# Attention output projection moved from split three-pass F32R operands to plain fp32 matmuls, with its weight staging, evacuation and semaphores

A Trainium2 kernel in raw Bass, reviewed for correctness before it was run.

## The reference

~~~python
import numpy as np
import jax
import jax.numpy as jnp
def _softmax(x, axis=-1):
    return jax.nn.softmax(x, axis=axis)
def _gelu(x):
    return jax.nn.gelu(x, approximate=True)
def _silu(x):
    return jax.nn.silu(x)
def _sigmoid(x):
    return jax.nn.sigmoid(x)
def _layernorm(x, axis=-1, eps=1e-05):
    m = jnp.mean(x, axis=axis, keepdims=True)
    v = jnp.var(x, axis=axis, keepdims=True)
    return (x - m) / jnp.sqrt(v + eps)
def _scatter_add(tgt, idx, src, axis=0):
    return tgt.at[idx].add(src)
def _segment_sum(src, seg, n):
    return jax.ops.segment_sum(src, seg, n)
kernel_name = 'mk_adaln_d1_jaxref_r4_bb4f68'
def setup_inputs(seed: int=0):
    np.random.seed(seed)
    _w = jnp.asarray
    def _L0_attn_setup():
        import jax, jax.numpy as jnp
        import numpy as np
        B, N, D = (2, 2048, 256)
        H, Dh = (16, 64)
        P = H * Dh
        EPS = 1e-06
        DECAY_BIAS_SHIFT = 2.0
        def _elu_plus_one(x):
            return jax.nn.elu(x) + 1.0
        def _ssd_scan(q, k, v, a, eps):
            qT = jnp.moveaxis(q, 2, 0)
            kT = jnp.moveaxis(k, 2, 0)
            vT = jnp.moveaxis(v, 2, 0)
            aT = jnp.moveaxis(a, 2, 0)
            Bb, Hh, _, Dk = q.shape
            Dv = v.shape[-1]
            S0 = jnp.zeros((Bb, Hh, Dk, Dv), q.dtype)
            z0 = jnp.zeros((Bb, Hh, Dk), q.dtype)
            def step(carry, inp):
                S, z = carry
                qt, kt, vt, at = inp
                S = at[..., None, None] * S + kt[..., :, None] * vt[..., None, :]
                z = at[..., None] * z + kt
                num = jnp.einsum('bhk,bhkv->bhv', qt, S)
                den = jnp.einsum('bhk,bhk->bh', qt, z) + eps
                return ((S, z), num / den[..., None])
            _, outT = jax.lax.scan(step, (S0, z0), (qT, kT, vT, aT))
            return jnp.moveaxis(outT, 0, 2)
        key = jax.random.key(seed)
        ks = jax.random.split(key, 7)
        s_in = 1.0 / np.sqrt(D)
        s_out = 1.0 / np.sqrt(P)
        return {'x': jax.random.normal(ks[0], (B, N, D), jnp.float32), 'Wq': jax.random.normal(ks[1], (D, P), jnp.float32) * s_in, 'Wk': jax.random.normal(ks[2], (D, P), jnp.float32) * s_in, 'Wv': jax.random.normal(ks[3], (D, P), jnp.float32) * s_in, 'Wo': jax.random.normal(ks[4], (P, D), jnp.float32) * s_out, 'Wa': jax.random.normal(ks[5], (D, H), jnp.float32) * s_in, 'ba': jnp.zeros((H,), jnp.float32)}
    _L0_attn_in = _L0_attn_setup()
    def _L0_ffn_setup():
        import jax, jax.numpy as jnp
        import numpy as np
        B, S, D, E, K = (4, 512, 256, 8, 2)
        EPS, W_THRES, TEMP = (0.0001, 0.1, 1.0)
        key = jax.random.key(seed)
        k1, k2, k3, k4, k5 = jax.random.split(key, 5)
        x = jax.random.normal(k1, (B, S, D), dtype=jnp.float32)
        gate_W = jax.random.normal(k2, (D, E), dtype=jnp.float32) * 0.02
        gate_b = jnp.zeros((E,), dtype=jnp.float32)
        expert_W = jax.random.normal(k3, (E, D, D), dtype=jnp.float32) * 0.02
        expert_b = jnp.zeros((E, D), dtype=jnp.float32)
        return {'x': x, 'gate_W': gate_W, 'gate_b': gate_b, 'expert_W': expert_W, 'expert_b': expert_b}
    _L0_ffn_in = _L0_ffn_setup()
    _L0_c = _w((lambda *s: np.random.randn(*s).astype(np.float32) * 0.05)(8, 256))
    _L0_wmod = _w((lambda *s: np.random.randn(*s).astype(np.float32) * 0.05)(256, 6 * 256) * 256 ** (-0.5))
    _d = {'L0_attn_x': _L0_attn_in['x'], 'L0_attn_Wq': _L0_attn_in['Wq'], 'L0_attn_Wk': _L0_attn_in['Wk'], 'L0_attn_Wv': _L0_attn_in['Wv'], 'L0_attn_Wo': _L0_attn_in['Wo'], 'L0_attn_Wa': _L0_attn_in['Wa'], 'L0_attn_ba': _L0_attn_in['ba'], 'L0_ffn_gate_W': _L0_ffn_in['gate_W'], 'L0_ffn_gate_b': _L0_ffn_in['gate_b'], 'L0_ffn_expert_W': _L0_ffn_in['expert_W'], 'L0_ffn_expert_b': _L0_ffn_in['expert_b'], 'L0_c': _L0_c, 'L0_wmod': _L0_wmod}
    _x0 = _d['L0_attn_x']
    _d['L0_attn_x'] = jax.random.normal(jax.random.fold_in(jax.random.key(seed), 1), (8, 2048, 256), dtype=_x0.dtype)
    del _x0
    return _d
def reference(L0_attn_x, L0_attn_Wq, L0_attn_Wk, L0_attn_Wv, L0_attn_Wo, L0_attn_Wa, L0_attn_ba, L0_ffn_gate_W, L0_ffn_gate_b, L0_ffn_expert_W, L0_ffn_expert_b, L0_c, L0_wmod):
    def _L0_attn_ref(x, Wq, Wk, Wv, Wo, Wa, ba):
        import jax, jax.numpy as jnp
        import numpy as np
        B, N, D = (2, 2048, 256)
        H, Dh = (16, 64)
        P = H * Dh
        EPS = 1e-06
        DECAY_BIAS_SHIFT = 2.0
        def _elu_plus_one(x):
            return jax.nn.elu(x) + 1.0
        def _ssd_scan(q, k, v, a, eps):
            qT = jnp.moveaxis(q, 2, 0)
            kT = jnp.moveaxis(k, 2, 0)
            vT = jnp.moveaxis(v, 2, 0)
            aT = jnp.moveaxis(a, 2, 0)
            Bb, Hh, _, Dk = q.shape
            Dv = v.shape[-1]
            S0 = jnp.zeros((Bb, Hh, Dk, Dv), q.dtype)
            z0 = jnp.zeros((Bb, Hh, Dk), q.dtype)
            def step(carry, inp):
                S, z = carry
                qt, kt, vt, at = inp
                S = at[..., None, None] * S + kt[..., :, None] * vt[..., None, :]
                z = at[..., None] * z + kt
                num = jnp.einsum('bhk,bhkv->bhv', qt, S)
                den = jnp.einsum('bhk,bhk->bh', qt, z) + eps
                return ((S, z), num / den[..., None])
            _, outT = jax.lax.scan(step, (S0, z0), (qT, kT, vT, aT))
            return jnp.moveaxis(outT, 0, 2)
        b, n, _ = x.shape
        q = (x @ Wq).reshape(b, n, H, Dh).transpose(0, 2, 1, 3)
        k = (x @ Wk).reshape(b, n, H, Dh).transpose(0, 2, 1, 3)
        v = (x @ Wv).reshape(b, n, H, Dh).transpose(0, 2, 1, 3)
        q = _elu_plus_one(q)
        k = _elu_plus_one(k)
        a = jax.nn.sigmoid(x @ Wa + ba + DECAY_BIAS_SHIFT)
        a = a.transpose(0, 2, 1)
        out = _ssd_scan(q, k, v, a, EPS)
        out = out.transpose(0, 2, 1, 3).reshape(b, n, P)
        return out @ Wo
    def _L0_ffn_ref(x, gate_W, gate_b, expert_W, expert_b):
        import jax, jax.numpy as jnp
        import numpy as np
        B, S, D, E, K = (4, 512, 256, 8, 2)
        EPS, W_THRES, TEMP = (0.0001, 0.1, 1.0)
        scores = jnp.maximum((x @ gate_W + gate_b) / TEMP, EPS)
        p = jax.nn.softmax(scores, axis=-1)
        _, topk_idx = jax.lax.top_k(p, K)
        topk_mask = jax.nn.one_hot(topk_idx, E, dtype=p.dtype).sum(-2) > 0
        w = jnp.maximum(p, W_THRES)
        w_gather = jnp.take_along_axis(w, topk_idx, axis=-1)
        total = jax.lax.stop_gradient(w_gather.sum(-1, keepdims=True))
        w = w / total
        comb = jnp.where(topk_mask, w, jnp.zeros_like(w))
        y = jnp.einsum('bsd,edf->bsef', x, expert_W) + expert_b
        out = jnp.einsum('bsef,bse->bsf', y, comb) / K
        return out
    x = L0_attn_x
    mod = (_silu(L0_c) @ L0_wmod).reshape(L0_c.shape[0], 6, 1, -1)
    sa, ca, ga, sb, cb, gb = (mod[:, 0], mod[:, 1], mod[:, 2], mod[:, 3], mod[:, 4], mod[:, 5])
    ga = (2 * (ga >= 0) - 1) * jnp.maximum(jnp.abs(ga), 0.25)
    gb = (2 * (gb >= 0) - 1) * jnp.maximum(jnp.abs(gb), 0.25)
    h = _layernorm(x, axis=-1) * (1 + ca) + sa
    x = x + ga * _L0_attn_ref(h, L0_attn_Wq, L0_attn_Wk, L0_attn_Wv, L0_attn_Wo, L0_attn_Wa, L0_attn_ba)
    h = _layernorm(x, axis=-1) * (1 + cb) + sb
    x = x + gb * _L0_ffn_ref(h, L0_ffn_gate_W, L0_ffn_gate_b, L0_ffn_expert_W, L0_ffn_expert_b)
    return x
_drawn_inputs = setup_inputs
def setup_inputs(seed=0):
    import zlib
    import numpy as np
    out = dict(_drawn_inputs(seed))
    spreads = {'L0_attn_ba': (0.0, 2.0), 'L0_ffn_gate_b': (0.0, 0.453), 'L0_ffn_expert_b': (0.0, 0.8)}
    factors = {'L0_attn_Wq': 21.962, 'L0_attn_Wk': 7.636, 'L0_attn_Wa': 3.105}
    for name, (base, spread) in spreads.items():
        noise = np.random.default_rng([zlib.crc32(name.encode()), seed]).standard_normal(out[name].shape)
        drawn = base * np.exp(spread * noise) if base else spread * noise
        out[name] = jnp.asarray(drawn.astype(out[name].dtype))
    for name, factor in factors.items():
        out[name] = (out[name] * factor).astype(out[name].dtype)
    return out
~~~

## The kernel before

This version passed the check below.

Parts that the change does not touch are left out, as marked.

~~~python
import concourse.bass as bass
from concourse import mybir
from contextlib import ExitStack
F32 = mybir.dt.float32
F32R = mybir.dt.float32r
ALU = mybir.AluOpType
ACT = mybir.ActivationFunctionType
AX_X = mybir.AxisListType.X
BATCH, SEQ, D = 8, 2048, 256
HEADS, DH = 16, 64
P_DIM = HEADS * DH
EXPERTS = 8
LN_EPS = 1e-5
DEN_EPS = 1e-6
DECAY_BIAS_SHIFT = 2.0
SCORE_EPS, W_THRES = 1e-4, 0.1
TOP_K = 2
GATE_FLOOR = 0.25
BIG = 3.0e38
CH = 128
HALF = CH // 2
SLICE = CH // 4
NCH = 4
GT = CH * NCH
NG = BATCH * SEQ // GT
GPB = SEQ // GT
KT = D // 128
PAIRS = HEADS // 2
PT = P_DIM // 128
VW = DH + 1
LO = 32
ROWS = LO + HEADS
ROWS_A = 64
# ... lines 34 to 44 left out
DENSE_JOBS = {(0, 0): ("wo", -1, 0), (0, 1): ("wo", -1, 1), (1, 0): ("v", 0, 4), (1, 1): ("v", 0, 5),
# ... lines 46 to 53 left out
def attention_steps(eng, step):
    for T in (-1, 0, 1):
        for u in range(PAIRS):
            step(T, T % 2, u)
    with eng.Fori(1, NG // 2 - 1) as i:
        for s in range(2):
            for u in range(PAIRS):
                step(i * 2 + s, s, u)
    for T in (NG - 2, NG - 1):
        for u in range(PAIRS):
            step(T, T % 2, u)
    step(NG, 0, 0)
# ... lines 66 to 75 left out
def adaln_block(nc, x, Wq, Wk, Wv, Wo, Wa, ba, gate_W, gate_b, expert_W, expert_b, c, wmod, out):
    tokens = x.rearrange("b (g c p) d -> (b g) p c d", p=CH, c=NCH)
    out_tokens = out.rearrange("b (g c p) d -> (b g) p c d", p=CH, c=NCH)
    x1_dram = nc.dram_tensor("x1_dram", [NG, CH, NCH, D], F32, kind="Internal").ap()
    gates_dram = nc.dram_tensor("gates_dram", [2, BATCH, D], F32, kind="Internal").ap()
    with ExitStack() as keep:
        mod = keep.enter_context(nc.sbuf_tensor("mod", [128, 4, KT, BATCH], F32))
        ident = keep.enter_context(nc.sbuf_tensor("ident", [128, 128], F32))
        bank = [keep.enter_context(nc.psum_tensor(f"bank{i}", [128, 512], F32)) for i in range(8)]
        attention_phase(nc, tokens, Wq, Wk, Wv, Wo, Wa, ba, c, wmod, x1_dram, gates_dram, mod, ident, bank)
        expert_phase(nc, x1_dram, gates_dram, gate_W, gate_b, expert_W, expert_b, out_tokens, mod, ident, bank)
def attention_phase(nc, tokens, Wq, Wk, Wv, Wo, Wa, ba, c, wmod, x1_dram, gates_dram, mod, ident, bank):
    with ExitStack() as ctx:
        def sb(name, shape, dt=F32):
            return ctx.enter_context(nc.sbuf_tensor(name, shape, dt))
        def sem(name):
            return ctx.enter_context(nc.semaphore(name))
        w_names = ["wq", "wk", "wv"]
        w_hi = {n: sb(n + "_hi", [128, KT, P_DIM], F32R) for n in w_names}
        w_lo = {n: sb(n + "_lo", [128, KT, P_DIM], F32R) for n in w_names}
        wo_hi, wo_lo = (sb("wo_" + h, [128, PT, D], F32R) for h in ("hi", "lo"))
        wa = sb("wa", [128, KT, HEADS])
        ba2 = sb("ba2", [128, HEADS])
        ga = sb("ga", [128, BATCH, D])
        eye4 = sb("eye4", [128, NCH, CH])
        head_sel = sb("head_sel", [ROWS, HEADS, DH], F32R)
        head_sel32 = sb("head_sel32", [ROWS, HEADS])
        zero_row = sb("zero_row", [HEADS, CH])
        bound = sb("bound", [128, NG // 2])
        neg_bound = sb("neg_bound", [128, NG // 2])
        half_neg = sb("half_neg", [128, NCH])
        silu_t = sb("silu_t", [128, KT, BATCH])
        x_in = sb("x_in", [128, NCH, D])
        x_res = sb("x_res", [128, NCH, D])
        xn = sb("xn", [128, NCH, D])
        stats = sb("stats", [128, NCH, 6])
        mean_var = sb("mean_var", [128, NCH, 2])
        var_eps = sb("var_eps", [128, NCH])
        rstd = sb("rstd", [128, NCH])
        h32 = sb("h32", [128, KT, GT])
        h_hi = [sb(f"h_hi{i}", [128, KT, GT], F32R) for i in range(2)]
        h_lo = [sb(f"h_lo{i}", [128, KT, GT], F32R) for i in range(2)]
        v_sb = sb("v_sb", [128, NCH, HEADS, VW])
        a_tok = sb("a_tok", [128, NCH, HEADS])
        a_cols = sb("a_cols", [128, NCH, ROWS_A + HEADS], F32R)
        lam_row = sb("lam_row", [HEADS, GT])
        az = [sb(f"az{i}", [ROWS, NCH, CH], F32R) for i in range(2)]
        lam = sb("lam", [ROWS, NCH, CH], F32R)
        oT_hi = sb("oT_hi", [128, PT, GT], F32R)
        oT_lo = sb("oT_lo", [128, PT, GT], F32R)
        q_sb = sb("q_sb", [128, GT])
        k_sb = sb("k_sb", [128, GT])
        positive = sb("positive", [128, GT])
        qs_sb = sb("qs_sb", [128, 2, GT])
        lam_end = sb("lam_end", [128, 2, NCH])
        decay = sb("decay", [128, 2, GT])
        p_sb = sb("p_sb", [128, 2, 2, GT])
        kd_sb = sb("kd_sb", [128, NCH, 128])
        s_mid = sb("s_mid", [128, 2, NCH - 1, 2 * VW])
        carry = sb("carry", [128, 2, PAIRS, 2 * VW])
        den = sb("den", [128, 2, NCH])
        rden = sb("rden", [128, 2, NCH])
        o_sb = sb("o_sb", [128, NCH, 128])
        c_sb, c_e = h32[0:BATCH, 0, 0:D], h32[0:BATCH, 0, D:2 * D]
        gates = kd_sb[0:BATCH, :, :].rearrange("b c n -> b (c n)").rearrange("b (s d) -> b s d", s=2)
        gates_sign = o_sb[0:BATCH, :, :].rearrange("b c n -> b (c n)").rearrange("b (s d) -> b s d", s=2)
        Q, K, SA, SB, KTR, NUM0, NUM1, DENSE = bank
        S = [SA, SB]
        U = [KTR[:, ch * 2 * VW:(ch + 1) * 2 * VW] for ch in range(NCH - 1)] + [NUM0[:, 0:2 * VW]]
        NUM = [NUM0, NUM1]
        wmod_loaded = sem("wmod_loaded"); small_loaded = sem("small_loaded"); w_loaded = [sem(f"w_loaded{i}") for i in range(5)]
        hi_split = sem("hi_split"); lo_split = sem("lo_split")
        consts_ready = sem("consts_ready"); carry_ready = sem("carry_ready"); ones_ready = sem("ones_ready"); fills = sem("fills")
        silu_e = sem("silu_e"); silu_step = sem("silu_step"); silu_ps = sem("silu_ps"); siluT_ready = sem("siluT_ready")
        mod_ps = sem("mod_ps"); mod_ready = sem("mod_ready"); gates_step = sem("gates_step")
        gates_stored = sem("gates_stored"); ga_loaded = sem("ga_loaded"); ba_ready = sem("ba_ready")
        x_loaded = sem("x_loaded"); res_loaded = sem("res_loaded"); x1_stored = sem("x1_stored")
        ln_step = sem("ln_step"); var_ready = sem("var_ready"); rstd_ready = sem("rstd_ready"); xn_ready = sem("xn_ready")
        hT_ps = sem("hT_ps"); h32_ready = sem("h32_ready"); h_hi_ready = sem("h_hi_ready"); h_lo_ready = sem("h_lo_ready")
        z_ps = sem("z_ps"); zb_ready = sem("zb_ready"); z_exp = sem("z_exp"); a_step = sem("a_step"); a_split = sem("a_split"); a_ready = sem("a_ready")
        arow_ps = sem("arow_ps"); az_ready = sem("az_ready")
        lam_step = sem("lam_step"); lam_hi_ready = sem("lam_hi_ready"); lam_ready = sem("lam_ready")
        v_ps = sem("v_ps"); v_ready = sem("v_ready")
        wo_ps = sem("wo_ps"); wo_scaled = sem("wo_scaled"); x1_ready = sem("x1_ready")
        stats_seen = sem("stats_seen")
        q_ps = sem("q_ps"); q_exp = sem("q_exp"); q_neg = sem("q_neg"); q_pos = sem("q_pos"); q_ready = sem("q_ready")
        k_ps = sem("k_ps"); k_exp = sem("k_exp"); k_neg = sem("k_neg"); k_pos = sem("k_pos"); k_ready = sem("k_ready")
        abc_ps = sem("abc_ps"); decay_ready = sem("decay_ready")
        lam_ps = sem("lam_ps"); qs_ready = sem("qs_ready"); lam_end_ready = sem("lam_end_ready")
        s_ps = sem("s_ps"); p_ready = sem("p_ready")
        ktr_ps = sem("ktr_ps"); kd_ready = sem("kd_ready")
        u_ps = sem("u_ps"); state_step = sem("state_step"); entry_clamped = sem("entry_clamped")
        num_ps = sem("num_ps"); den_step = sem("den_step"); o_ready = sem("o_ready")
        oT_ps = sem("oT_ps"); oT_hi_ready = sem("oT_hi_ready"); oT_lo_ready = sem("oT_lo_ready")
        def wide(t, dims):
            return t.rearrange(f"p {dims} -> p ({dims})")
        p_flat, v_flat = wide(p_sb[:, :, :, :], "a h n"), wide(v_sb[:, :, :, :], "c h v")
        carry_flat = wide(carry[:, :, :, :], "a h v")
        wmod_half = [t[:, 0:KT * 3 * D].rearrange("p (k n) -> p k n", k=KT) for t in (p_flat, carry_flat)]
        W, WO = KT * P_DIM, PT // 2 * D
        WQ, WV, WK, WO0, WO1 = range(5)
        big_w = [(Wq, w_hi["wq"], w_lo["wq"], v_flat[:, 0:W]), (Wv, w_hi["wv"], w_lo["wv"], v_flat[:, W:2 * W]),
                 (Wk, w_hi["wk"], w_lo["wk"], p_flat[:, 0:W]),
                 (Wo[0:P_DIM // 2], wo_hi[:, 0:PT // 2, :], wo_lo[:, 0:PT // 2, :], wide(x_res[:, :, :], "c d")),
                 (Wo[P_DIM // 2:], wo_hi[:, PT // 2:, :], wo_lo[:, PT // 2:, :], wide(qs_sb[:, :, :], "a n"))]
        SPLIT_AT = {0: (WQ,), 1: (WV,), 3: (WK,), 4: (WO0, WO1)}
        SMALL = 3
        MOD_A = 4
        SECTION = [0, 1, 3, 4]
        block = ctx.enter_context(nc.Block())
        @block.sync
        def _(sp):
            wm = wmod.rearrange("(k p) n -> p k n", p=128)
            sp.dma_start(c_sb, c).then_inc(small_loaded, 16)
            sp.dma_start(ba2[:, :], ba.partition_broadcast(128)).then_inc(small_loaded, 16)
            sp.dma_start(wa[:, :, :], Wa.rearrange("(k p) n -> p k n", p=128)).then_inc(small_loaded, 16)
            sp.dma_start(x_in[:, :, :], tokens[0]).then_inc(x_loaded, 16)
            for half in range(2):
                sp.dma_start(wmod_half[half], wm[:, :, half * 3 * D:(half + 1) * 3 * D]).then_inc(wmod_loaded, 16)
            for n, (src, _, _, raw) in enumerate(big_w):
                if n == WK:
                    sp.wait_ge(mod_ps, 1)
                rows = src.rearrange("(k p) n -> p k n", p=128)
                sp.dma_start(raw.rearrange("p (k n) -> p k n", n=src.shape[1]), rows).then_inc(w_loaded[n], 16)
            sp.wait_ge(gates_step, 4)
            sp.dma_start(gates_dram.rearrange("s b d -> b s d"), gates).then_inc(gates_stored, 16)
            sp.wait_ge(gates_stored, 16)
            sp.dma_start(ga[:, :, :], gates_dram[0].partition_broadcast(128)).then_inc(ga_loaded, 16)
            def step(T, s, u):
                if u == 0 and exists(T - 1):
                    after(sp, x1_ready, T * 2)
                    sp.dma_start(x1_dram[bass.ds(T - 1, 1)].rearrange("g p c d -> (g p) c d"), x_res[:, :, :])\
                      .then_inc(x1_stored, 16)
                if u == 0 and exists(T):
                    if isinstance(T, int) and T == 0:
                        sp.wait_ge(lo_split, WO0 + 1)
                    after(sp, x1_stored, T * 16)
                    sp.dma_start(x_res[:, :, :], tokens[bass.ds(T, 1)].rearrange("g p c d -> (g p) c d"))\
                      .then_inc(res_loaded, 16)
                if u == 4 and exists(T + 2):
                    sp.wait_ge(xn_ready, T + 2)
                    sp.dma_start(x_in[:, :, :], tokens[bass.ds(T + 2, 1)].rearrange("g p c d -> (g p) c d"))\
                      .then_inc(x_loaded, 16)
            attention_steps(sp, step)
            sp.wait_ge(x1_stored, 16 * NG)
        @block.gpsimd
        def _(pool):
            def reciprocal_deviation(T):
# ... lines 224 to 248 left out
            def h_low(T, s, kt):
                pool.wait_ge(h_hi_ready, T * 2 + kt + 1)
                pool.tensor_tensor(h_lo[s][:, kt, :], h32[:, kt, :], h_hi[s][:, kt, :].bitcast(F32), ALU.subtract)\
                    .then_inc(h_lo_ready, 1)
            def lam_low(T):
                pool.wait_ge(lam_hi_ready, T + 1)
                hi, lo = (lam[at:at + HEADS, :, :].rearrange("r c i -> r (c i)") for at in (0, LO))
                pool.tensor_tensor(lo, lam_row[:, :], hi.bitcast(F32), ALU.subtract).then_inc(lam_ready, 1)
            def add_residual(T, j):
                if j == 0:
# ... lines 259 to 262 left out
            def step(T, s, u):
# ... lines 264 to 278 left out
                if leads(T) and u == 4:
                    pool.wait_ge(lo_split, WV + 1)
                    pool.memset(v_sb[:, :, :, DH:VW], 1.0).then_inc(ones_ready, 1)
                    pool.wait_ge(ones_ready, 1)
# ... lines 283 to 289 left out
        def _(act):
            act.wait_ge(small_loaded, 16 * SMALL)
            act.activation(c_e, c_sb, ACT.Exp, scale=-1.0).then_inc(silu_e, 1)
            def split_weight(n):
                _, hi, _, raw = big_w[n]
                act.wait_ge(w_loaded[n], 16)
                act.activation(wide(hi[:, :, :], "k n"), raw, ACT.Copy).then_inc(hi_split, 1)
            def v_out(T, half, ch):
                act.wait_ge(v_ps, T * 8 + half * NCH + ch + 1)
                hs = half * (HEADS // 2)
                act.activation(v_sb[:, ch, hs:hs + HEADS // 2, 0:DH],
                               DENSE[:, :].rearrange("p (h d) -> p h d", d=DH), ACT.Copy).then_inc(v_ready, 1)
            def h_out(T, s, kt):
                act.wait_ge(hT_ps, T * 2 + kt + 1)
# ... lines 304 to 308 left out
                act.wait_ge(h32_ready, T * 2 + kt + 1)
                act.activation(h_hi[s][:, kt, :], h32[:, kt, :], ACT.Copy).then_inc(h_hi_ready, 1)
            def dense_out(T, s, u, part):
                job, of, so, k = dense_at(T, s, u, part)
# ... lines 313 to 316 left out
                if job == "a":
                    act.wait_ge(arow_ps, of + 1)
                    after(act, abc_ps, ((of - 1) * PAIRS + PAIRS - 1) * 2)
                    act.activation(az[so][:, :, :].rearrange("r c i -> r (c i)"), DENSE[0:ROWS, :], ACT.Copy)\
                       .then_inc(az_ready, 1)
            def step(T, s, u):
                Tb, _, b = unit(T, u, 1)
                Ta, _, a = unit(T, u, 2)
                if exists(Tb):
                    if isinstance(Tb, int) and b == 0:
                        act.wait_ge(gates_stored, 16)
                    act.wait_ge(decay_ready, 2 * b + 2)
                    act.wait_ge(ktr_ps, b + 1)
                    for ch in range(NCH):
                        for hd in range(2):
                            ins = act.activation(kd_sb[:, ch, hd * DH:(hd + 1) * DH],
                                                 KTR[:, ch * CH + hd * DH:ch * CH + (hd + 1) * DH], ACT.Copy,
                                                 scale=decay[:, hd, (ch + 1) * CH - 1:(ch + 1) * CH])
                    ins.then_inc(kd_ready, 1)
                if exists(Ta):
                    act.wait_ge(q_ps, a + 1)
                    after(act, qs_ready, a)
# ... lines 339 to 343 left out
                dense_out(T, s, u, 0)
                if exists(Ta):
                    act.wait_ge(k_ps, a + 1)
                    act.activation(k_sb[:, :], K[:, :], ACT.Relu, scale=-1.0).then_inc(k_neg, 1)
                    act.wait_ge(q_ready, a + 1)
                    act.activation(positive[:, :], K[:, :], ACT.Relu).then_inc(k_pos, 1)
                    act.wait_ge(k_neg, a + 1)
                    act.activation(k_sb[:, :], k_sb[:, :], ACT.Exp, scale=-1.0).then_inc(k_exp, 1)
                if u == 4 and exists(T + 1):
                    act.wait_ge(zb_ready, T + 2)
                    act.activation(a_tok[:, :, :], a_tok[:, :, :], ACT.Exp, scale=-1.0).then_inc(z_exp, 1)
                dense_out(T, s, u, 1)
                if leads(T):
                    for n in SPLIT_AT.get(u, ()):
                        split_weight(n)
                if exists(T):
                    n = T * PAIRS + u
                    act.wait_ge(oT_ps, n + 1)
                    act.activation(oT_hi[:, u, :], K[:, :], ACT.Copy).then_inc(oT_hi_ready, 1)
                if u == 5 and exists(T + 1):
                    act.wait_ge(lam_step, (T + 2) * NCH)
                    after(act, lam_ps, (T + 1) * PAIRS)
                    act.activation(lam[0:HEADS, :, :].rearrange("r c i -> r (c i)"), lam_row[:, :], ACT.Copy)\
                       .then_inc(lam_hi_ready, 1)
            attention_steps(act, step)
        @block.tensor
        def _(pe):
            pe.wait_ge(consts_ready, 8)
            pe.wait_ge(silu_step, 3)
            for kt in range(KT):
                mm = pe.transpose(DENSE[:, kt * BATCH:(kt + 1) * BATCH], c_e[:, kt * 128:(kt + 1) * 128],
                                  ident[0:BATCH, 0:BATCH])
            mm.then_inc(silu_ps, 1)
            pe.wait_ge(siluT_ready, 1)
            pe.wait_ge(wmod_loaded, 32)
            for m, sec in enumerate(SECTION):
                for kt in range(KT):
# ... lines 381 to 391 left out
            pe.wait_ge(gates_step, 3)
            def three_pass(dst, pairs):
                last = len(pairs) - 1
                for n, (s_hi, s_lo, m_hi, m_lo) in enumerate(pairs):
# ... lines 396 to 399 left out
            def project(Tn, sn, p, w, dst, done):
                h, l = h_hi[sn], h_lo[sn]
                cols = slice(p * 128, (p + 1) * 128)
                three_pass(dst[:, :], [(w_hi[w][:, kt, cols], w_lo[w][:, kt, cols], h[:, kt, :], l[:, kt, :])
                                       for kt in range(KT)]).then_inc(done, 1)
            def h_job(T, kt):
# ... lines 406 to 413 left out
            def z_job(T):
                pe.wait_ge(h32_ready, T * 2 + 2)
                for ch in range(NCH):
                    for kt in range(KT):
                        for at in range(0, CH, SLICE):
                            mm = pe.matmul(DENSE[at:at + SLICE, ch * HEADS:(ch + 1) * HEADS],
                                           h32[:, kt, ch * CH + at:ch * CH + at + SLICE], wa[:, kt, :],
                                           start=(kt == 0), stop=(kt == KT - 1))
                mm.then_inc(z_ps, 1)
            def arow_job(T):
                pe.wait_ge(a_ready, T + 1)
                pe.wait_ge(v_ready, T * 8 + 1)
                for ch in range(NCH):
                    mm = pe.transpose(DENSE[0:ROWS_A + HEADS, ch * CH:(ch + 1) * CH], a_cols[:, ch, :].bitcast(F32),
                                      ident[:, :])
                mm.then_inc(arow_ps, 1)
            def v_job(T, s, half, ch):
                n = T * 8 + half * NCH + ch
                if half == 0 and ch == 0:
                    pe.wait_ge(zb_ready, T + 1)
                    after(pe, num_ps, ((T - 1) * PAIRS + PAIRS // 2) * 2)
                elif half == 1 and ch == 0:
                    after(pe, wo_scaled, T * 2)
# ... lines 437 to 442 left out
                else:
                    pe.wait_ge(v_ready, n)
                if isinstance(T, int) and T == 0 and n == 0:
                    pe.wait_ge(lo_split, WV + 1)
                pe.wait_ge(h_lo_ready, T * 2 + 2)
                tok = slice(ch * CH, (ch + 1) * CH)
                cols = slice(half * 512, (half + 1) * 512)
                three_pass(DENSE[:, :], [(h_hi[s][:, kt, tok], h_lo[s][:, kt, tok], w_hi["wv"][:, kt, cols],
                                          w_lo["wv"][:, kt, cols]) for kt in range(KT)]).then_inc(v_ps, 1)
            def wo_job(T, j):
                if j == 0:
                    after(pe, v_ready, T * 8 + (12 if exists(T + 1) else 8))
                    pe.wait_ge(oT_lo_ready, T * PAIRS + PAIRS)
                    if isinstance(T, int) and T == 0:
                        pe.wait_ge(lo_split, WO1 + 1)
                else:
                    pe.wait_ge(wo_scaled, T * 2 + 1)
                for i in range(2):
                    tok = slice((2 * j + i) * CH, (2 * j + i + 1) * CH)
                    mm = three_pass(DENSE[:, i * D:(i + 1) * D],
                                    [(oT_hi[:, pt, tok], oT_lo[:, pt, tok], wo_hi[:, pt, :], wo_lo[:, pt, :])
                                     for pt in range(PT)])
                mm.then_inc(wo_ps, 1)
            def dense_job(T, s, u, part):
                job, of, so, k = dense_at(T, s, u, part)
                if job == "wo":
                    wo_job(of, k)
                if job == "v":
                    v_job(of, so, k // NCH, k % NCH)
                if job == "h":
                    h_job(of, k)
                if job == "z":
                    z_job(of)
                if job == "a":
                    arow_job(of)
            def step(T, s, u):
                n = T * PAIRS + u
                Tb, pb, b = unit(T, u, 1)
                Ta, pa, a = unit(T, u, 2)
                sa = s if u + 2 < PAIRS else 1 - s
                if exists(Tb):
                    pe.wait_ge(q_ready, b + 1)
                    pe.wait_ge(k_ready, b + 1)
                    pe.wait_ge(decay_ready, 2 * b + 2)
                    for ch in range(NCH):
                        tok = slice(ch * CH, (ch + 1) * CH)
                        for hd in range(2):
                            rows = slice(hd * DH, (hd + 1) * DH)
                            mm = pe.matmul(S[hd][:, tok], k_sb[rows, tok], q_sb[rows, tok], start=True, stop=True)
                            if ch == NCH - 1:
                                mm.then_inc(s_ps, 1)
# ... lines 494 to 496 left out
                    mm.then_inc(ktr_ps, 1)
                if exists(Ta):
                    pe.wait_ge(h_lo_ready, Ta * 2 + 2)
                    if isinstance(Ta, int) and a == 0:
                        pe.wait_ge(lo_split, WK + 1)
                    after(pe, qs_ready, a)
                    project(Ta, sa, pa, "wq", Q, q_ps)
                dense_job(T, s, u, 0)
                if exists(Ta):
                    pe.wait_ge(az_ready, Ta + 1)
                    after(pe, p_ready, 2 * a)
                    for hd in range(2):
                        hcol = head_sel[:, 2 * pa + hd, 0:1]
                        pe.matmul(S[hd][:, :], hcol.to_broadcast([ROWS, 128]),
                                  az[sa][:, :, :].rearrange("r c i -> r (c i)"),
                                  start=True, stop=True).then_inc(abc_ps, 1)
                    after(pe, oT_lo_ready, a - 2)
                    project(Ta, sa, pa, "wk", K, k_ps)
                if exists(T):
                    pe.wait_ge(qs_ready, n + 1)
                    pe.wait_ge(p_ready, 2 * n + 2)
                    pe.wait_ge(state_step, n * 8 + 8)
                    after(pe, o_ready, 2 * n)
                    for ch in range(NCH):
                        tok = slice(ch * CH, (ch + 1) * CH)
                        state = carry[:, s, u, :] if ch == 0 else s_mid[:, u % 2, ch - 1, :]
                        at = (ch % 2) * 2 * VW
                        pe.matmul(NUM[ch // 2][:, at:at + 2 * VW], qs_sb[:, u % 2, tok], state, start=(ch % 2 == 0), stop=False)
                    for ch in range(NCH):
                        for hd in range(2):
# ... lines 527 to 534 left out
                        if ch % 2:
                            mm.then_inc(num_ps, 1)
                if exists(Ta):
                    pe.wait_ge(lam_ready, Ta + 1)
                    pe.wait_ge(q_pos, a + 1)
                    pe.matmul(Q[:, :], head_sel[:, 2 * pa:2 * pa + 2, :].rearrange("r h d -> r (h d)"),
# ... lines 541 to 548 left out
                if exists(Tb):
                    pe.wait_ge(kd_ready, b + 1)
                    if isinstance(Tb, int) and b == 0:
                        pe.wait_ge(ones_ready, 1)
                    pe.wait_ge(v_ready, Tb * 8 + (NCH if pb < PAIRS // 2 else 2 * NCH))
                    states(range(NCH - 1))
                dense_job(T, s, u, 1)
# ... lines 556 to 567 left out
                if exists(T):
                    transpose_o(1).then_inc(oT_ps, 1)
            attention_steps(pe, step)
        @block.vector
        def _(dve):
# ... lines 573 to 586 left out
            def split_weight(n):
                _, hi, lo, raw = big_w[n]
                dve.wait_ge(hi_split, n + 1)
                dve.tensor_tensor(wide(lo[:, :, :], "k n"), raw, wide(hi[:, :, :], "k n").bitcast(F32), ALU.subtract)\
                   .then_inc(lo_split, 1)
            def wo_out(T, s, j):
                b = batch_row(T)
# ... lines 594 to 623 left out
            def sigmoid_step(T, k):
# ... lines 625 to 632 left out
                if k == 2:
                    dve.wait_ge(a_step, T * 3 + 2)
                    dve.tensor_copy(hi, a.bitcast(F32)).then_inc(a_step, 1)
                if k == 3:
                    dve.wait_ge(a_step, T * 3 + 3)
                    dve.tensor_tensor(lo, a.bitcast(F32), hi.bitcast(F32), ALU.subtract).then_inc(a_split, 1)
                if k == 4:
                    dve.wait_ge(a_split, T + 1)
# ... lines 641 to 656 left out
            def chain(Tb, sb_, pb, b, ch, hd):
                entry = carry[:, sb_, pb, :]
                nb = pb % 2
                if ch == 0 and hd == 0:
                    if sb_ == 0 and not (isinstance(Tb, int) and Tb == 0):
                        i = Tb >> 1
                        dve.wait_ge(state_step, (b - PAIRS + 1) * 8)
                        dve.tensor_scalar(entry, entry, bound[:, bass.ds(i, 1)], neg_bound[:, bass.ds(i, 1)],
                                          ALU.min, ALU.max).then_inc(entry_clamped, 1)
                        dve.wait_ge(entry_clamped, Tb * (PAIRS // 2) - PAIRS + pb + 1)
                    if isinstance(Tb, int) and b == 0:
                        dve.wait_ge(carry_ready, 1)
# ... lines 669 to 680 left out
            def step(T, s, u):
# ... lines 682 to 685 left out
                na = u % 2
                sb_ = s if u + 1 < PAIRS else 1 - s
                if exists(Tb):
                    for hd in range(2):
# ... lines 690 to 697 left out
                dense_out(T, s, u, 0)
                if exists(Ta):
                    after(dve, kd_ready, a)
                    for hd in range(2):
# ... lines 702 to 714 left out
                                          num[:, :, 0:DH], rden[:, half, :].unsqueeze(2).to_broadcast([128, 4, DH]),
                                          ALU.mult).then_inc(o_ready, 1)
                for k in range((NCH - 1) * 2):
                    if exists(Tb):
                        chain(Tb, sb_, pb, b, k // 2, k % 2)
                    if u == 4 and exists(T + 1):
                        sigmoid_step(T + 1, k)
                if exists(Ta):
                    dve.wait_ge(lam_ps, a + 1)
                    dve.tensor_copy(lam_end[:, na, :].unsqueeze(2),
                                    Q[:, :].rearrange("p (c i) -> p c i", i=CH)[:, :, CH - 1:CH]).then_inc(lam_end_ready, 1)
                    dve.wait_ge(q_ready, a + 1)
                    if isinstance(Ta, int) and a == 0:
                        dve.wait_ge(lo_split, WO1 + 1)
                    dve.tensor_tensor(qs_sb[:, na, :], Q[:, :], q_sb[:, :], ALU.mult).then_inc(qs_ready, 1)
                dense_out(T, s, u, 1)
                if exists(Tb):
                    for hd in range(2):
                        chain(Tb, sb_, pb, b, NCH - 1, hd)
                if leads(T):
                    for k in SPLIT_AT.get(u, ()):
                        split_weight(k)
                if exists(T):
                    dve.wait_ge(oT_hi_ready, n + 1)
                    dve.tensor_tensor(oT_lo[:, u, :], K[:, :], oT_hi[:, u, :].bitcast(F32), ALU.subtract)\
                       .then_inc(oT_lo_ready, 1)
            ln_stats(0)
            ln_apply(0)
            dve.wait_ge(mod_ps, 1)
            mods = SA[:, 0:MOD_A * KT * BATCH].rearrange("p (m k b) -> p m k b", k=KT, b=BATCH)
            for m in range(MOD_A):
                dve.tensor_scalar(mod[:, m, :, :], mods[:, m, :, :], float(m % 2), None, ALU.add)\
                   .then_inc(mod_ready, 1)
            g_ps = SB[0:BATCH, :].rearrange("b (s d) -> b s d", s=2)
            dve.tensor_scalar(gates_sign, g_ps, 0.0, 2.0, ALU.is_ge, ALU.mult).then_inc(gates_step, 1)
            dve.tensor_scalar(gates, g_ps, -1.0, None, ALU.mult).then_inc(gates_step, 1)
            dve.wait_ge(gates_step, 2)
            dve.scalar_tensor_tensor(gates, g_ps, GATE_FLOOR, gates, ALU.max, ALU.max).then_inc(gates_step, 1)
# ... lines 753 to 755 left out
def expert_phase(nc, x1_dram, gates_dram, gate_W, gate_b, expert_W, expert_b, out_tokens, mod, ident, bank):
    EW = EXPERTS * D
    EB = 512 // D
    BLOCKS = 2 * EXPERTS // EB
    EB_ROWS = 2 * LO + EXPERTS
    BLOCK_ADDS = 2 * EB
    with ExitStack() as ctx:
        def sb(name, shape, dt=F32):
            return ctx.enter_context(nc.sbuf_tensor(name, shape, dt))
        def sem(name):
            return ctx.enter_context(nc.semaphore(name))
        ew_hi, ew_lo = (sb("ew_" + h, [128, KT, EXPERTS, D], F32R) for h in ("hi", "lo"))
        ew_raw = sb("ew_raw", [128, KT, EXPERTS, D])
        eb_raw = sb("eb_raw", [EB_ROWS, D])
# ... lines 770 to 790 left out
        Y = bank[0:4]
        HT, GATE, BIAS = bank[4], bank[5], bank[6:8]
# ... lines 793 to 804 left out
        ROUTE = 20
        ROUTE_BLOCK = 3
        ADDS = BLOCKS * BLOCK_ADDS
# ... lines 808 to 868 left out
        def _(act):
            def group(T, s):
                if exists(T):
                    for j in range(2):
                        act.wait_ge(bias_ps, T * 2 + j + 1)
                        after(act, result_ready, (T - 2) * 2 + j + 1)
                        act.activation(acc[s % 2][:, 2 * j:2 * j + 2, :], BIAS[j][:, :].rearrange("p (c d) -> p c d", d=D),
                                       ACT.Copy).then_inc(acc_ready, 1)
                if not exists(T + 1):
                    return
# ... lines 879 to 882 left out
                for kt in range(KT):
# ... lines 884 to 886 left out
                    act.wait_ge(h32_ready, Tn * 2 + kt + 1)
                    act.activation(h_hi[sn][:, kt, :], h32[:, kt, :], ACT.Copy).then_inc(h_hi_ready, 1)
                if leads(T):
                    for q in range(EXPERTS // EB):
                        act.wait_ge(ew_loaded[q], 16 * EB)
                        act.activation(piece(ew_hi, q), piece(ew_raw, q), ACT.Copy).then_inc(hi_split, 1)
                act.wait_ge(route_exp_in, Tn + 1)
                act.activation(p[:, :, :], sc[:, :, :], ACT.Exp).then_inc(route_exp, 1)
                if leads(T):
                    act.wait_ge(eb_loaded, 16 * 3)
                    act.activation(eb[:, :], eb_raw[:, :], ACT.Copy).then_inc(eb_hi, 1)
                act.wait_ge(combT_ps, Tn + 1)
                after(act, bias_ps, Tn * 2)
                act.activation(combT[:, :], GATE[0:EB_ROWS, :], ACT.Copy).then_inc(combT_ready, 1)
            expert_groups(act, group)
        @block.tensor
        def _(pe):
            def y_block(T, s, j):
# ... lines 905 to 907 left out
                if isinstance(T, int) and T == 0 and pair == 0:
                    pe.wait_ge(lo_split, q + 1)
                for i in range(2):
                    y = Y[2 * (j % 2) + i]
# ... lines 912 to 970 left out
        def _(dve):
# ... lines 972 to 974 left out
            def split_low(q):
                dve.wait_ge(hi_split, q + 1)
                dve.tensor_tensor(piece(ew_lo, q), piece(ew_raw, q), piece(ew_hi, q).bitcast(F32), ALU.subtract)\
                   .then_inc(lo_split, 1)
            def add(T, s, m):
                j, k = m // BLOCK_ADDS, m % BLOCK_ADDS
# ... lines 981 to 1017 left out
            def route(Tn, sn, between):
# ... lines 1019 to 1032 left out
                counted(dve.tensor_reduce(red[:, 0, :], s_, AX_X, ALU.max))
                dve.tensor_tensor(s_, s_, per_expert(red[:, 0, :]), ALU.subtract).then_inc(route_exp_in, 1)
                dve.wait_ge(route_exp, Tn + 1)
                counted(dve.tensor_reduce(red[:, 1, :], p_, AX_X, ALU.add))
# ... lines 1037 to 1063 left out
                dve.wait_ge(comb_hi, Tn + 1)
                dve.tensor_tensor(cols[1], comb[sn][:, :, :], cols[0].bitcast(F32), ALU.subtract).then_inc(comb_split, 1)
            def group(T, s):
                def adds(m0, m1):
# ... lines 1068 to 1103 left out
_INS = ["L0_attn_x", "L0_attn_Wq", "L0_attn_Wk", "L0_attn_Wv", "L0_attn_Wo", "L0_attn_Wa", "L0_attn_ba",
        "L0_ffn_gate_W", "L0_ffn_gate_b", "L0_ffn_expert_W", "L0_ffn_expert_b", "L0_c", "L0_wmod"]
_OUTS = [((BATCH, SEQ, D), "float32")]
def kernel(**inputs):
# ... lines 1108 to 1113 left out
    for name in _INS:
        a = _np.ascontiguousarray(inputs[name])
        arrays[f"in_{name}_dram"] = a
        args.append(nc.dram_tensor(f"in_{name}_dram", a.shape, _mybir.dt.from_np(a.dtype), kind="ExternalInput").ap())
    for i, (shape, dtype) in enumerate(_OUTS):
        dt = _mybir.dt.from_np(_np.dtype(dtype))
        args.append(nc.dram_tensor(f"out_{i}_dram", shape, dt, kind="ExternalOutput").ap())
# ... lines 1121 to 1125 left out
~~~

## The change

The output projection no longer splits `Wo` and the transposed attention output into high and low F32R halves. `Wo` is loaded once, straight into a resident fp32 tile `wo_sb`. ScalarE evacuates each transposed pair from bank K into one fp32 tile `oT`, and `wo_job` multiplies the two with ordinary fp32 accumulation. This removes one VectorE subtraction per unit, two weight splits and their staging in `x_res` and `qs_sb`, and about 24 KiB of SBUF per partition.

~~~diff
--- before.py
+++ after.py
@@ -92,9 +92,9 @@
             return ctx.enter_context(nc.semaphore(name))
         w_names = ["wq", "wk", "wv"]
         w_hi = {n: sb(n + "_hi", [128, KT, P_DIM], F32R) for n in w_names}
         w_lo = {n: sb(n + "_lo", [128, KT, P_DIM], F32R) for n in w_names}
-        wo_hi, wo_lo = (sb("wo_" + h, [128, PT, D], F32R) for h in ("hi", "lo"))
+        wo_sb = sb("wo_sb", [128, PT, D])
         wa = sb("wa", [128, KT, HEADS])
         ba2 = sb("ba2", [128, HEADS])
         ga = sb("ga", [128, BATCH, D])
         eye4 = sb("eye4", [128, NCH, CH])
@@ -120,10 +120,9 @@
         a_cols = sb("a_cols", [128, NCH, ROWS_A + HEADS], F32R)
         lam_row = sb("lam_row", [HEADS, GT])
         az = [sb(f"az{i}", [ROWS, NCH, CH], F32R) for i in range(2)]
         lam = sb("lam", [ROWS, NCH, CH], F32R)
-        oT_hi = sb("oT_hi", [128, PT, GT], F32R)
-        oT_lo = sb("oT_lo", [128, PT, GT], F32R)
+        oT = sb("oT", [128, PT, GT])
         q_sb = sb("q_sb", [128, GT])
         k_sb = sb("k_sb", [128, GT])
         positive = sb("positive", [128, GT])
         qs_sb = sb("qs_sb", [128, 2, GT])
@@ -142,9 +141,9 @@
         Q, K, SA, SB, KTR, NUM0, NUM1, DENSE = bank
         S = [SA, SB]
         U = [KTR[:, ch * 2 * VW:(ch + 1) * 2 * VW] for ch in range(NCH - 1)] + [NUM0[:, 0:2 * VW]]
         NUM = [NUM0, NUM1]
-        wmod_loaded = sem("wmod_loaded"); small_loaded = sem("small_loaded"); w_loaded = [sem(f"w_loaded{i}") for i in range(5)]
+        wmod_loaded = sem("wmod_loaded"); small_loaded = sem("small_loaded"); w_loaded = [sem(f"w_loaded{i}") for i in range(3)]; wo_loaded = sem("wo_loaded")
         hi_split = sem("hi_split"); lo_split = sem("lo_split")
         consts_ready = sem("consts_ready"); carry_ready = sem("carry_ready"); ones_ready = sem("ones_ready"); fills = sem("fills")
         silu_e = sem("silu_e"); silu_step = sem("silu_step"); silu_ps = sem("silu_ps"); siluT_ready = sem("siluT_ready")
         mod_ps = sem("mod_ps"); mod_ready = sem("mod_ready"); gates_step = sem("gates_step")
@@ -165,21 +164,19 @@
         s_ps = sem("s_ps"); p_ready = sem("p_ready")
         ktr_ps = sem("ktr_ps"); kd_ready = sem("kd_ready")
         u_ps = sem("u_ps"); state_step = sem("state_step"); entry_clamped = sem("entry_clamped")
         num_ps = sem("num_ps"); den_step = sem("den_step"); o_ready = sem("o_ready")
-        oT_ps = sem("oT_ps"); oT_hi_ready = sem("oT_hi_ready"); oT_lo_ready = sem("oT_lo_ready")
+        oT_ps = sem("oT_ps"); oT_ready = sem("oT_ready")
         def wide(t, dims):
             return t.rearrange(f"p {dims} -> p ({dims})")
         p_flat, v_flat = wide(p_sb[:, :, :, :], "a h n"), wide(v_sb[:, :, :, :], "c h v")
         carry_flat = wide(carry[:, :, :, :], "a h v")
         wmod_half = [t[:, 0:KT * 3 * D].rearrange("p (k n) -> p k n", k=KT) for t in (p_flat, carry_flat)]
-        W, WO = KT * P_DIM, PT // 2 * D
-        WQ, WV, WK, WO0, WO1 = range(5)
+        W = KT * P_DIM
+        WQ, WV, WK = range(3)
         big_w = [(Wq, w_hi["wq"], w_lo["wq"], v_flat[:, 0:W]), (Wv, w_hi["wv"], w_lo["wv"], v_flat[:, W:2 * W]),
-                 (Wk, w_hi["wk"], w_lo["wk"], p_flat[:, 0:W]),
-                 (Wo[0:P_DIM // 2], wo_hi[:, 0:PT // 2, :], wo_lo[:, 0:PT // 2, :], wide(x_res[:, :, :], "c d")),
-                 (Wo[P_DIM // 2:], wo_hi[:, PT // 2:, :], wo_lo[:, PT // 2:, :], wide(qs_sb[:, :, :], "a n"))]
-        SPLIT_AT = {0: (WQ,), 1: (WV,), 3: (WK,), 4: (WO0, WO1)}
+                 (Wk, w_hi["wk"], w_lo["wk"], p_flat[:, 0:W])]
+        SPLIT_AT = {0: (WQ,), 1: (WV,), 3: (WK,)}
         SMALL = 3
         MOD_A = 4
         SECTION = [0, 1, 3, 4]
         block = ctx.enter_context(nc.Block())
@@ -196,8 +193,9 @@
                 if n == WK:
                     sp.wait_ge(mod_ps, 1)
                 rows = src.rearrange("(k p) n -> p k n", p=128)
                 sp.dma_start(raw.rearrange("p (k n) -> p k n", n=src.shape[1]), rows).then_inc(w_loaded[n], 16)
+            sp.dma_start(wo_sb[:, :, :], Wo.rearrange("(k p) n -> p k n", p=128)).then_inc(wo_loaded, 16)
             sp.wait_ge(gates_step, 4)
             sp.dma_start(gates_dram.rearrange("s b d -> b s d"), gates).then_inc(gates_stored, 16)
             sp.wait_ge(gates_stored, 16)
             sp.dma_start(ga[:, :, :], gates_dram[0].partition_broadcast(128)).then_inc(ga_loaded, 16)
@@ -206,10 +204,8 @@
                     after(sp, x1_ready, T * 2)
                     sp.dma_start(x1_dram[bass.ds(T - 1, 1)].rearrange("g p c d -> (g p) c d"), x_res[:, :, :])\
                       .then_inc(x1_stored, 16)
                 if u == 0 and exists(T):
-                    if isinstance(T, int) and T == 0:
-                        sp.wait_ge(lo_split, WO0 + 1)
                     after(sp, x1_stored, T * 16)
                     sp.dma_start(x_res[:, :, :], tokens[bass.ds(T, 1)].rearrange("g p c d -> (g p) c d"))\
                       .then_inc(res_loaded, 16)
                 if u == 4 and exists(T + 2):
@@ -358,9 +354,9 @@
                         split_weight(n)
                 if exists(T):
                     n = T * PAIRS + u
                     act.wait_ge(oT_ps, n + 1)
-                    act.activation(oT_hi[:, u, :], K[:, :], ACT.Copy).then_inc(oT_hi_ready, 1)
+                    act.activation(oT[:, u, :], K[:, :], ACT.Copy).then_inc(oT_ready, 1)
                 if u == 5 and exists(T + 1):
                     act.wait_ge(lam_step, (T + 2) * NCH)
                     after(act, lam_ps, (T + 1) * PAIRS)
                     act.activation(lam[0:HEADS, :, :].rearrange("r c i -> r (c i)"), lam_row[:, :], ACT.Copy)\
@@ -451,18 +447,18 @@
                                           w_lo["wv"][:, kt, cols]) for kt in range(KT)]).then_inc(v_ps, 1)
             def wo_job(T, j):
                 if j == 0:
                     after(pe, v_ready, T * 8 + (12 if exists(T + 1) else 8))
-                    pe.wait_ge(oT_lo_ready, T * PAIRS + PAIRS)
+                    pe.wait_ge(oT_ready, T * PAIRS + PAIRS)
                     if isinstance(T, int) and T == 0:
-                        pe.wait_ge(lo_split, WO1 + 1)
+                        pe.wait_ge(wo_loaded, 16)
                 else:
                     pe.wait_ge(wo_scaled, T * 2 + 1)
                 for i in range(2):
                     tok = slice((2 * j + i) * CH, (2 * j + i + 1) * CH)
-                    mm = three_pass(DENSE[:, i * D:(i + 1) * D],
-                                    [(oT_hi[:, pt, tok], oT_lo[:, pt, tok], wo_hi[:, pt, :], wo_lo[:, pt, :])
-                                     for pt in range(PT)])
+                    for pt in range(PT):
+                        mm = pe.matmul(DENSE[:, i * D:(i + 1) * D], oT[:, pt, tok], wo_sb[:, pt, :],
+                                       start=(pt == 0), stop=(pt == PT - 1))
                 mm.then_inc(wo_ps, 1)
             def dense_job(T, s, u, part):
                 job, of, so, k = dense_at(T, s, u, part)
                 if job == "wo":
@@ -509,9 +505,9 @@
                         hcol = head_sel[:, 2 * pa + hd, 0:1]
                         pe.matmul(S[hd][:, :], hcol.to_broadcast([ROWS, 128]),
                                   az[sa][:, :, :].rearrange("r c i -> r (c i)"),
                                   start=True, stop=True).then_inc(abc_ps, 1)
-                    after(pe, oT_lo_ready, a - 2)
+                    after(pe, oT_ready, a - 2)
                     project(Ta, sa, pa, "wk", K, k_ps)
                 if exists(T):
                     pe.wait_ge(qs_ready, n + 1)
                     pe.wait_ge(p_ready, 2 * n + 2)
@@ -723,22 +719,16 @@
                     dve.wait_ge(lam_ps, a + 1)
                     dve.tensor_copy(lam_end[:, na, :].unsqueeze(2),
                                     Q[:, :].rearrange("p (c i) -> p c i", i=CH)[:, :, CH - 1:CH]).then_inc(lam_end_ready, 1)
                     dve.wait_ge(q_ready, a + 1)
-                    if isinstance(Ta, int) and a == 0:
-                        dve.wait_ge(lo_split, WO1 + 1)
                     dve.tensor_tensor(qs_sb[:, na, :], Q[:, :], q_sb[:, :], ALU.mult).then_inc(qs_ready, 1)
                 dense_out(T, s, u, 1)
                 if exists(Tb):
                     for hd in range(2):
                         chain(Tb, sb_, pb, b, NCH - 1, hd)
                 if leads(T):
                     for k in SPLIT_AT.get(u, ()):
                         split_weight(k)
-                if exists(T):
-                    dve.wait_ge(oT_hi_ready, n + 1)
-                    dve.tensor_tensor(oT_lo[:, u, :], K[:, :], oT_hi[:, u, :].bitcast(F32), ALU.subtract)\
-                       .then_inc(oT_lo_ready, 1)
             ln_stats(0)
             ln_apply(0)
             dve.wait_ge(mod_ps, 1)
             mods = SA[:, 0:MOD_A * KT * BATCH].rearrange("p (m k b) -> p m k b", k=KT, b=BATCH)
~~~

## The check

The check is the build for the chip, then a run in the instruction-level simulator with its race detector on. The run must end, and the outputs must be finite and agree with the reference within bounds. The ways it can end:

A. it passes
B. a data race: two accesses to the same memory (SBUF, PSUM or DRAM) that nothing orders, a PSUM bank conflict among them
C. a semaphore race: a wait that different increments can meet, or an increment or clear that is not ordered with a wait and can change what the wait sees
D. deadlock or hang: instructions wait on each other for ever, whether the build finds the cycle, the simulator stops, or the run times out
E. NaN or inf turns up in an output or on the way
F. wrong values: finite, but they differ from the reference by more than the check allows
G. a read of memory that was never written or still holds another tile's data, or an access out of bounds
H. the build refuses the kernel: no space, an operand or instruction that the hardware rules do not allow, or a check of the builder such as low-precision accumulation
I. the chip stops the program with an error

## The review, before the run

The riskiest part is not the new matmul. It is the ordering that the deleted `dve.wait_ge(oT_hi_ready, n + 1)` and `oT_lo_ready` used to give to unrelated buffers. Below, n is the unit of a step, b = n+1 and a = n+2.

**What VectorE loses.**
- `o_sb`: VectorE overwrites it in step n+1 while the PE transposes of unit n may still read it. The visible numerator matmuls that raise `num_ps` for n+1 follow `transpose_o(1)` of step n in PE program order. The skill's tensor engine page says matmuls complete in order. A normalisation that consumes `num_ps` is therefore behind those reads; its exact wait line is not shown.
- `p_sb[b%2]`: its last reader is the PE in step n-1. The S matmuls raising `s_ps` come later in PE order.
- `qs_sb[:, na]`: unit a shares its slot with unit n. `dve.wait_ge(lam_ps, a + 1)` precedes the write, and the lam matmul follows the unit-n numerator matmuls on PE.
- `decay`: `after(dve, kd_ready, a)` remains.
- `s_mid`, `carry`: guarded by `state_step` and by later PE increments.
- `lam_row`: `lam_ps` follows `lam_ready`, which follows the ScalarE copy and the Pool subtraction.

**What PE loses.** `oT_lo_ready` told PE that VectorE had finished step n-1. The remaining PE uses of VectorE results have their own waits, among them `qs_ready`, `p_ready`, `state_step` at `n * 8 + 8`, `o_ready`, `decay_ready`, `wo_scaled`, `zb_ready`. The KTR rewrite at the start of the next step comes before the old `oT_lo_ready` wait, so that wait never protected it.

**Bank K.** ScalarE is now the only reader of the transposes. `after(pe, oT_ready, a - 2)` asks for n copies at step n, which is every earlier unit. The next key projection therefore cannot overwrite an unread K. No second engine reads the bank any more.

**`oT` reuse.** `wo_job` waits for `oT_ready` at `T * PAIRS + PAIRS`, all eight slices. For the last group that is 31·8+8 = 256, the exact total. Slot 0 is rewritten in the next group's u=0 after `oT_ps`. That increment follows `dense_job(T, s, u, 1)`, the second half of the projection, on PE.

**Weights.** `wo_sb` has one writer, a DMA raising `wo_loaded` by 16. PE waits for 16 before the first use at integer T=0. The `(k p) n -> p k n` layout puts row 128k+p at `[p, k]`. This matches the two old half loads and the pair order of `oT[:, u, :]`.

**Split counts.** `hi_split` and `lo_split` now end at 3. The visible `lo_split` waits are `WV + 1` = 2 and `WK + 1` = 3. `WO0` and `WO1` are gone from all visible code, and `w_loaded` has three entries for three transfers.

**Staging.** `x_res` and `qs_sb` no longer hold raw weights, so their guards can go. The deleted VectorE wait on `WO1 + 1` also covered the Wk read from `p_flat` before the first write of `p_sb`. That is still ordered: PE waits for `lo_split` at 3 before the first query projection. It raises `s_ps` for b=0 later, and VectorE's first `p_sb` write depends on those S results.

**Matmul rules and PSUM.** K=128, M=128, N=256, both operands F32, output F32. Plain fp32 matmuls already run in `z_job`, in the S products and in the numerator. The two 256-column groups in DENSE run one after the other. The skill's PSUM page says a first-matmul flag clears bits and not data, so the first half survives.

**Space and numerics.** Wo and output tiles shrink from 48 to 24 KiB per partition. Unsplit fp32 should be no less accurate than the three-pass form. `oT` and `wo_sb` are fully written before use.

**Deadlock.** The only new wait is on a DMA issued before SP's gate wait. Every other edge is removed or moved to an earlier event.

The place deserving least trust is the deleted VectorE wait, since part of that engine's step is not shown. Visible PE order closes the buffers traced.

Chances: A 87%, B 6%, C 1%, D 1%, E 1%, F 1%, G 1%, H 2%, I 0%.

Forecast: A

## The result

The version failed with a data race.

~~~text
PsumBankConflict: PSUM bank conflict (core 0): PE WRITE(bank1) and the earlier Activation READ(bank1) both use PSUM bank 1, partitions 0-31, and nothing orders them: the earlier instruction is Activation instruction #4323 and engine PE is only synchronized with Activation instructions through #4322. Two engines may not access one 2048-byte PSUM bank within the same 32-partition quadrant at the same time, reads included and whether or not their bytes overlap (here partitions 0-127 on Activation and 0-127 on PE): the bank is one single-ported RAM per partition and the hardware does not arbitrate. On trn2 the NEFF runs to completion and NRT reports TRAINIUM_NC_ERROR_TYPE_PSUM_COLLISION (NRT_EXEC_COMPLETED_WITH_ERR, code 1004), a colliding read can return corrupted data and a colliding Activation or DVE write is mostly dropped; measured for every pairing of a PE write, an Activation read or write and a DVE read or write in one block, clean across quadrants and across banks. Order the two with a semaphore wait, or put them on different banks. (neuron-cc's scheduler fences such pairs, in a pass concourse does not run; Tile serializes the accesses to each PSUM bank.)
Prior Instruction I-2132 : ACT Activation wait:S[oT_ps]>=255 out=[dt.float32@oT_set+3072:[[4096, 128], [1, 512]]] in=[dt.float32@bank1_set:[[512, 128], [1, 512]], 0, 1, 0] func=ActivationFunctionType.Copy  update:S[oT_ready]++1
Current Instruction I-7210 :  PE Matmult wait:S[o_ready]>=511 out=[dt.float32@bank1_set:[[512, 128], [1, 128]]] in=[dt.float32@ident_set:[[128, 128], [1, 128]], dt.float32@o_sb_set:[[512, 128], [1, 128]]] start_tensor_calc=True stop_tensor_calc=True is_transpose=True tile_size=(128, 128) tile_position=(0, 0) 
~~~

## The repair

A later version passed the same check. Against the failing version:

~~~diff
--- before.py
+++ after.py
@@ -551,18 +551,20 @@
                 dense_job(T, s, u, 1)
                 def transpose_o(half):
                     pe.wait_ge(o_ready, 2 * n + half + 1)
                     for ch in (2 * half, 2 * half + 1):
                         mm = pe.transpose(K[:, ch * CH:(ch + 1) * CH], o_sb[:, ch, :], ident[:, :])
                     return mm
                 if exists(T):
                     if exists(Ta):
                         pe.wait_ge(k_pos, a + 1)
+                    else:
+                        after(pe, oT_ready, n)
                     transpose_o(0)
                 if exists(Tb):
                     after(pe, o_ready, 2 * b - 1)
                     states(range(NCH - 1, NCH))
                 if exists(T):
                     transpose_o(1).then_inc(oT_ps, 1)
             attention_steps(pe, step)
         @block.vector
         def _(dve):
~~~

## Why

The fault is a lost order on bank 1. `Q, K, SA, SB, KTR, NUM0, NUM1, DENSE = bank` makes bank 1 the tile `K`.

**Which trips.** The numbers in the message name them.
- The ScalarE copy waits for `oT_ps` >= 255. With `act.wait_ge(oT_ps, n + 1)`, that is n = 254. The output offset 3072 = 6·512 agrees: T = 31, u = 6.
- The PE instruction is a transpose waiting for `o_ready` >= 511. With `pe.wait_ge(o_ready, 2 * n + half + 1)`, that is n = 255, half 0: T = 31, u = 7, the last unit.

So the last unit's transposes overwrite `K` with no proof that unit 254 has been copied out of it.

**Why earlier units are ordered.** While unit n+2 exists, two lines protect `K`, both under `exists(Ta)`.
- `after(pe, oT_ready, a - 2)` precedes the key projection.
- `pe.wait_ge(k_pos, a + 1)` precedes the transposes. ScalarE raises that value in step n, after its step n-1 copy.

With 256 units, a = n+2 exists only up to n = 253.

At n = 254 neither line runs, but Tb (b = 255) still exists. `pe.wait_ge(kd_ready, b + 1)` then waits for decay copies that ScalarE issues in step 254, after its copy of unit 253. At n = 255 Tb is gone too, so no visible PE wait reaches unit 254's copy. The message fits: PE is synchronized with Activation only through #4322, and the copy is #4323.

**What held it before.** In step 254 VectorE ran `dve.wait_ge(oT_hi_ready, n + 1)` and then the subtraction that read `K`. In step 255 it produced the `o_ready` increments that PE waits for. VectorE program order therefore carried both reads of `K` to PE through `o_ready`. The change deleted the subtraction and its wait, so at n = 255 `o_ready` no longer shows that ScalarE's copy of unit 254 is done.

**The repair.** The `else: after(pe, oT_ready, n)` ahead of `transpose_o(0)` runs only where T exists and Ta does not, at n = 254 and 255. At n = 255 it asks for 255 copies, units 0 to 254, so the conflicting read has completed. The second half follows in PE order.

It adds no cycle. ScalarE's copy 254 needs `oT_ps` at 255, which PE raises at the end of step 254, before the new wait. At n = 254 the new wait repeats what `kd_ready` already gives.

This cures the fault rather than silencing the check: it waits on the reader's own completion. The repair changes nothing else and passed the check. The fp32 matmuls, the `wo_sb` load and the removed staging guards therefore needed no further fix.

**Not settled.** `after`, `exists`, `unit` and most of the dense-job table are left out. They are read here as a wait on a positive value, 0 <= T < NG, and n+1 or n+2. The evidence also does not show whether the two instructions overlapped in simulated time, or only lacked an order.

## On a chip

It can do harm on a chip: the Trainium skill's PSUM page says a PE write meeting a ScalarE read in one bank and quadrant raises a collision error with status 1004, and that the read mostly returns wrong data. Without overlap, transposes running before the copy would still replace unit 254's output with unit 255's, by the code. Nothing shown says how often the timing would come close enough, since PE first waits for VectorE to normalise unit 255.

## The review in hindsight

The step that went wrong is: "`after(pe, oT_ready, a - 2)` asks for n copies at step n, which is every earlier unit. The next key projection therefore cannot overwrite an unread K." It assumed that this wait runs in every step and that the key projection is always the next writer of `K`.

The printed code shows otherwise. The wait stands under `if exists(Ta):`, while the transposes stand under `if exists(T):`. In the last two steps the transposes are the only writers of `K` in the code shown. Walking n = 254 and 255 would have left the bank without that guard.

The review opened in the right direction, with ordering that the deleted waits gave to unrelated buffers. Of what PE loses, it then asked whether PE's "uses of VectorE results have their own waits", and looked at KTR. It did not ask which ScalarE events VectorE had been relaying through `o_ready`, so `K` was missing from the list of what was lost.

The body of `transpose_o` and its `k_pos` wait are left out above, so the exact guard could not be read. The claim of safety still rested on a conditional line.

## What to carry to other kernels

When a change removes an engine's stage between a producer and a consumer, list what that stage's waits carried to third engines through its later semaphores, not only the data it produced. For each PSUM bank, check every writer against each other engine's last access, also in the drain steps of a software pipeline, where waits guarded by the existence of a later unit vanish while the writes remain. Put the waits for those accesses on a path that runs wherever the overwriting instruction runs.
